# A change to a kernel

A Trainium2 kernel in Tile. Each change is traced through the code before it is run; then its result is given, and at the end why.

## The inputs

From the reference program:

~~~python
kernel_name = 'mk_seq_postln_d1_jaxref_r8_d91f28'
~~~

The reference program's inputs, by name, type and shape:

~~~text
L0_attn_x: float32 [8, 512, 256]
L0_attn_w_qkv: float32 [256, 768]
L0_attn_w_out: float32 [256, 256]
L0_ffn_gate_w: float32 [16, 256]
L0_ffn_gate_b: float32 [16]
L0_ffn_w1: float32 [16, 176, 256]
L0_ffn_b1: float32 [16, 176]
L0_ffn_w2: float32 [16, 256, 176]
L0_ffn_b2: float32 [16, 256]
L0_ffn_w3: float32 [16, 176, 256]
L0_ffn_b3: float32 [16, 176]
L0_ffn_ws1: float32 [352, 256]
L0_ffn_bs1: float32 [352]
L0_ffn_ws2: float32 [256, 352]
L0_ffn_bs2: float32 [256]
L0_ffn_ws3: float32 [352, 256]
L0_ffn_bs3: float32 [352]
~~~

## The kernel

This version passes the check below. Parts that the changes do not touch are left out, as marked.

~~~python
from contextlib import ExitStack
import concourse.bass as bass
import concourse.tile as tile
from concourse import mybir
from concourse.bass import ds, ts
from concourse.masks import make_causal_mask, make_identity
from concourse._compat import with_exitstack
F32 = mybir.dt.float32
I32 = mybir.dt.int32
AF = mybir.ActivationFunctionType
ALU = mybir.AluOpType
AX = mybir.AxisListType
ET = mybir.EngineType
PSUM = bass.MemoryType.PSUM
DRAM = bass.MemoryType.DRAM
P = 128
NEG = -1.0e30
BIG = 3.4e38
EPS = 1e-05
HD = 16
TOP_K = 6
NOWHERE = 1 << 20
GROUPS = (2, 4, 2)
SWAP = [(i + HD) % 32 for i in range(32)]
# ... lines 25 to 40 left out
):
    nc = tc.nc
    B, S, D = x.shape
    NT = S // P
    ND = D // P
    E = gate_w.shape[1]
    EH = w1.shape[1] // (E + 2)
    HC = EH // 2
    HR = E * EH
    HS = 2 * EH
    WE = 2 * 2 * EH + 2 * D
    NH = (HR + HS + P - 1) // P
    NHS = NH - HR // P
    assert D == 2 * P and S == 512 and HR % P == 0 and sum(GROUPS) == B
    def rows(j):
        return min(P, HS - j * P)
    const = ctx.enter_context(tc.tile_pool(name="const", bufs=1))
    one = ctx.enter_context(tc.tile_pool(name="one", bufs=1))
    two = ctx.enter_context(tc.tile_pool(name="two", bufs=2))
    three = ctx.enter_context(tc.tile_pool(name="three", bufs=3))
    four = ctx.enter_context(tc.tile_pool(name="four", bufs=4))
    eight = ctx.enter_context(tc.tile_pool(name="eight", bufs=8))
    ten = ctx.enter_context(tc.tile_pool(name="ten", bufs=8))
    many = ctx.enter_context(tc.tile_pool(name="many", bufs=14))
    dram = ctx.enter_context(tc.tile_pool(name="dram", bufs=1, space=DRAM))
    ps_o = ctx.enter_context(tc.tile_pool(name="ps_o", bufs=1, space=PSUM))
    ps = ctx.enter_context(tc.tile_pool(name="ps", bufs=7, space=PSUM))
    xts = {}
    def load_x(b):
        t = two.tile([P, NT, E + D], F32, tag="x", name=f"x_{b}")
        nc.sync.dma_start(out=t[:, :, E:], in_=x[b].rearrange("(t p) d -> p t d", p=P))
        xts[b] = t
    load_x(0)
    wqkv_sb = const.tile([P, ND, 3 * D], F32, name="wqkv_sb")
    nc.scalar.dma_start(out=wqkv_sb, in_=w_qkv.rearrange("(c p) n -> p c n", p=P))
    wout_sb = const.tile([P, ND, D], F32, name="wout_sb")
    nc.sync.dma_start(out=wout_sb, in_=w_out.rearrange("(c p) n -> p c n", p=P))
    gw_sb = const.tile([P, ND, E], F32, name="gw_sb")
    nc.sync.dma_start(out=gw_sb, in_=gate_w.rearrange("(c p) n -> p c n", p=P))
    gb_sb = const.tile([P, E], F32, name="gb_sb")
    nc.sync.dma_start(out=gb_sb, in_=gate_b.partition_broadcast(P))
    b1_sb = const.tile([P, NH], F32, name="b1_sb")
    nc.sync.dma_start(out=b1_sb, in_=b1)
    b3_sb = const.tile([P, NH], F32, name="b3_sb")
    nc.sync.dma_start(out=b3_sb, in_=b3)
    ws13_sb = const.tile([P, ND, 2 * HS], F32, name="ws13_sb")
    for i, w in enumerate((w1, w3)):
        nc.sync.dma_start(
            out=ws13_sb[:, :, ts(i, HS)], in_=w[:, HR:].rearrange("(c p) n -> p c n", p=P)
        )
    ws2_sb = const.tile([P, NHS, D], F32, name="ws2_sb")
# ... lines 92 to 94 left out
    LAST = rows(NHS - 1)
# ... lines 96 to 98 left out
    we_sb = const.tile([P, E * WE], F32, name="we_sb")
    wev = we_sb.rearrange("p (e n) -> p e n", e=E)
    for c in range(ND):
        for i, w in enumerate((w1, w3)):
            nc.sync.dma_start(
                out=wev[:, :, (2 * c + i) * EH : (2 * c + i + 1) * EH],
                in_=w[ts(c, P), :HR].rearrange("p (e n) -> p e n", e=E),
            )
    for c in range(2):
        nc.sync.dma_start(
            out=wev[:HC, :, 4 * EH + c * D : 4 * EH + (c + 1) * D],
            in_=w2[:HR, :].rearrange("(e c p) d -> c p e d", c=2, p=HC)[c],
        )
    nc.sync.dma_start(
        out=wev[HC : HC + 1, :, 4 * EH + D :], in_=b2[:E, :].unsqueeze(0)
    )
    ident = const.tile([P, P], F32, name="ident")
    make_identity(nc, ident)
    none = const.tile([P, E + S], F32, name="none")
    mask = none[:, E:]
    nc.gpsimd.memset(mask[:, : S - P], 0.0)
    nc.vector.memset(none[:, :E].bitcast(I32), NOWHERE)
    make_causal_mask(nc, mask[:, S - P :], NEG)
    par = const.tile([P, 2], F32, name="par")
    nc.vector.tensor_reduce(
        par, ident.rearrange("p (g s i) -> p s g i", s=2, i=HD), AX.XY, ALU.add
    )
    lower = const.tile([P, E, E], F32, name="lower")
    nc.gpsimd.memset(lower, 1.0)
    nc.gpsimd.affine_select(
        out=lower,
        in_=lower,
        pattern=[[1, E], [-1, E]],
        compare_op=ALU.is_gt,
        fill=0.0,
        base=0,
        channel_multiplier=0,
    )
    ones = const.tile([P, P], F32, name="ones")
    nc.gpsimd.memset(ones, 1.0)
    before = const.tile([P, P], F32, name="before")
    nc.gpsimd.affine_select(
        out=before,
        in_=ones,
        pattern=[[1, P]],
        compare_op=ALU.is_gt,
        fill=0.0,
        base=0,
        channel_multiplier=-1,
    )
    kio = const.tile([P, TOP_K], F32, name="kio")
    nc.gpsimd.iota(
        kio, [[1, TOP_K]], base=0, channel_multiplier=0, allow_small_or_imprecise_dtypes=True
    )
    eio = const.tile([P, E], F32, name="eio")
# ... lines 154 to 156 left out
    pio = const.tile([P, 1], F32, name="pio")
# ... lines 158 to 160 left out
    pio6 = const.tile([P, 1], F32, name="pio6")
    nc.gpsimd.iota(
        pio6, [[0, 1]], base=0, channel_multiplier=TOP_K, allow_small_or_imprecise_dtypes=True
    )
    tio = const.tile([P, NT * max(GROUPS)], F32, name="tio")
    nc.gpsimd.iota(
        tio,
        [[P, NT * max(GROUPS)]],
        base=0,
        channel_multiplier=0,
        allow_small_or_imprecise_dtypes=True,
    )
    nhalf = const.tile([P, 1], F32, name="nhalf")
    nc.gpsimd.memset(nhalf, -0.5)
    hbs1 = const.tile([P, NHS], F32, name="hbs1")
    nc.vector.tensor_scalar_mul(hbs1, b1_sb[:, HR // P :], 0.5)
    bs3_sb = b3_sb[:, HR // P :]
    v2 = const.tile([P, NT, 8, 3, HD], F32, name="v2")
    nc.gpsimd.memset(v2, 1.0)
    hTs = []
    for i in range(2):
        t = const.tile([P, 2, P], F32, tag=f"hT{i}", name=f"hT{i}")
        nc.gpsimd.memset(t, 1.0)
        hTs.append(t)
    sh_last = const.tile([P, S], F32, name="sh_last")
    nc.gpsimd.memset(sh_last, 1.0)
    flats = dram.tile([2, HR], F32, tag="flats", name="flats")
    shift = dram.tile([E, 2 * EH], F32, tag="shift", name="shift")
    def shifts():
        for i, b_sb in enumerate((b1_sb, b3_sb)):
            pt = ps.tile([HR // P, P], F32, tag="ps", name=f"bt_{i}")
            nc.tensor.transpose(pt, b_sb[:, : HR // P], ident)
            bt = two.tile([HR // P, P], F32, tag="xgT", name=f"bts_{i}")
            nc.vector.tensor_copy(bt, pt)
            nc.sync.dma_start(out=flats[i].rearrange("(j p) -> j p", p=P), in_=bt)
        later(6, load_shifts)
    def load_shifts():
        lack = ten.tile([E, 2, EH], F32, tag="eT", name="lack")
        nc.sync.dma_start(out=lack, in_=flats.rearrange("i (e n) -> e i n", e=E))
        haves = []
        for c in range(ND):
            have = four.tile([E, 2, EH], F32, tag="yg", name=f"have_{c}")
            for i, w in enumerate((w1, w3)):
                nc.sync.dma_start(
                    out=have[:, i, :],
                    in_=w[(c + 1) * P - 1, :HR].rearrange("(e n) -> e n", e=E),
                )
            haves.append(have)
        def end_shifts():
            for have in haves:
                nc.vector.tensor_sub(lack, lack, have)
            nc.vector.tensor_scalar_mul(lack, lack, 0.5)
            nc.sync.dma_start(out=shift, in_=lack.rearrange("e i n -> e (i n)"))
        later(6, end_shifts)
    def shift_weights(e):
        c = four.tile([P, 2 * EH], F32, tag="yg", name=f"shift_{e}")
        nc.sync.dma_start(out=c, in_=shift[e].partition_broadcast(P))
        w = wev[:, e, : 4 * EH].rearrange("p (c n) -> p c n", c=ND)
        c = c.unsqueeze(1).to_broadcast([P, ND, 2 * EH])
        later(2, lambda: nc.vector.tensor_add(w, w, c))
    def moments(xt, nm):
        st = four.tile([P, nc.vector.BN_STATS_DIM], F32, tag="st", name=f"st_{nm}")
        nc.vector.bn_stats(st, xt)
        mv = four.tile([P, nc.vector.BN_AGGR_DIM], F32, tag="mv", name=f"mv_{nm}")
        nc.vector.bn_aggr(mv, st)
        rstd = four.tile([P, 1], F32, tag="rstd", name=f"rstd_{nm}")
        nc.vector.tensor_scalar_add(mv[:, 1:2], mv[:, 1:2], EPS)
        with tc.high_priority(offset=300):
            nc.gpsimd.tensor_tensor(rstd, mv[:, 1:2], nhalf, ALU.pow)
        return mv, rstd
    def scale(xt, mv, rstd):
        nc.vector.tensor_scalar(xt, xt, mv[:, 0:1], rstd, ALU.subtract, ALU.mult)
    class Group:
        pass
    groups, group_of = [], {}
    for g, n in enumerate(GROUPS):
# ... lines 237 to 240 left out
        o.tiles = n * S * TOP_K // P + E - 1
        assert o.tiles <= P
        o.xs = dram.tile([(E * o.cap) + E * P, E + D], F32, tag=f"xs{g}", name=f"xs_{g}")
        o.ys = dram.tile([n * S * TOP_K, D], F32, tag=f"ys{g}", name=f"ys_{g}")
        o.acc = dram.tile([n * S, D], F32, tag=f"acc{g}", name=f"acc_{g}")
# ... lines 246 to 251 left out
    po_bank = ps_o.tile([P, ND, 2, P], F32, tag="po", name="po")
    clock = {"now": 0}
    due = {}
    def later(n, fn, last=False):
        due.setdefault(clock["now"] + n, ([], []))[last or n > 2].append(fn)
    vals = []
    for i in range(2):
        t = const.tile([P, 3, E], F32, tag=f"vals{i}", name=f"vals{i}")
        nc.gpsimd.tensor_copy(t[:, 1, :], eio)
        vals.append(t)
    def attention(b):
        grp = group_of[b]
        st = {}
        def transpose_x():
            xT = st["xT"] = one.tile([P, ND, S], F32, tag="xT", name=f"xT_{b}")
            for c in range(ND):
                tp = ps.tile([P, S], F32, tag="ps", name=f"xp_{b}_{c}")
                for t in range(NT):
                    nc.tensor.transpose(tp[:, ts(t, P)], xts[b][:, t, E + c * P : E + (c + 1) * P], ident)
                nc.scalar.copy(xT[:, c, :], tp)
        def project_qk(m):
            xT = st["xT"]
            if m == 0:
                st["qT"] = one.tile([P, ND, 2, S], F32, tag="qT", name=f"qT_{b}")
                st["kT"] = one.tile([P, ND, S], F32, tag="kT", name=f"kT_{b}")
            qT, kT = st["qT"], st["kT"]
            for w in range(2):
                pr = ps.tile([P, S], F32, tag="ps", name=f"qk_{b}_{m}_{w}")
                for c in range(ND):
                    nc.tensor.matmul(
                        pr,
                        lhsT=wqkv_sb[:, c, w * D + m * P : w * D + (m + 1) * P],
                        rhs=xT[:, c, :],
                        start=(c == 0),
                        stop=(c == ND - 1),
                    )
                if w == 0:
                    for i in range(2):
                        nc.scalar.mul(qT[:, m, i, :], pr, par[:, i : i + 1])
                else:
                    nc.scalar.copy(kT[:, m, :], pr)
        def project_v():
            xT = st["xT"]
            for t in range(NT):
                pv = ps.tile([P, D], F32, tag="ps", name=f"v_{b}_{t}")
                for c in range(ND):
                    nc.tensor.matmul(
                        pv,
                        lhsT=xT[:, c, ts(t, P)],
                        rhs=wqkv_sb[:, c, 2 * D : 3 * D],
                        start=(c == 0),
                        stop=(c == ND - 1),
                    )
                (nc.scalar.copy if t % 2 else nc.vector.tensor_copy)(
                    v2[:, t, :, ::2, :], pv.rearrange("p (g s i) -> p g s i", s=2, i=HD)
                )
        def scores(q, m, s):
            n = (q + 1) * P
            qT, kT = st["qT"], st["kT"]
            es = []
            nb = four.tile([P, 4], F32, tag="nb", name=f"nb_{b}_{q}_{m}_{s}")
            scs = []
            for r in range(4):
                sc = ps.tile([P, S], F32, tag="ps", name=f"sc_{b}_{q}_{m}_{s}_{r}")
                nc.tensor.matmul(
                    sc[:, :n],
                    lhsT=qT[ts(r, 32), m, s, ts(q, P)],
                    rhs=kT[ts(r, 32), m, :n],
                    start=True,
                    stop=True,
                )
                scs.append(sc)
            for r in range(4):
                e = eight.tile([P, S], F32, tag="e", name=f"e_{b}_{q}_{m}_{s}_{r}")
                nc.vector.tensor_tensor_reduce(
                    out=e[:, :n],
                    in0=scs[r][:, :n],
                    in1=mask[:, S - n :],
                    scale=-0.25,
                    scalar=BIG,
                    op0=ALU.add,
                    op1=ALU.min,
                    accum_out=nb[:, r : r + 1],
                )
                nc.gpsimd.tensor_scalar(
                    e[:, :n], e[:, :n], -1.0, nb[:, r : r + 1], ALU.mult, ALU.add
                )
                es.append(e)
            return es
        def turn_weights(q, m, s, es):
            eTs = []
            for k in range(q + 1):
                tp = ps.tile([P, S], F32, tag="ps", name=f"tp_{b}_{q}_{m}_{s}_{k}")
                for r in range(4):
                    nc.tensor.transpose(tp[:, ts(r, P)], es[r][:, ts(k, P)], ident)
                eT = ten.tile([P, S], F32, tag="eT", name=f"eT_{b}_{q}_{m}_{s}_{k}")
                nc.scalar.activation(eT, tp, AF.Exp)
                eTs.append(eT)
            return eTs
        def weighted_v(q, m, s, eTs, po):
            for k in range(q + 1):
                for r in range(4):
                    nc.tensor.matmul(
                        po[ts(r, 32), s, :],
                        lhsT=v2[:, k, 4 * m + r, s : s + 2, :].rearrange("p h i -> p (h i)"),
                        rhs=eTs[k][:, ts(r, P)],
                        start=(k == 0),
                        stop=(k == q),
                    )
        def normalize(q, m, po, aT):
            nm = f"{b}_{q}_{m}"
            t = []
            for i in range(2):
                a = two.tile([P, P], F32, tag=f"t{i}", name=f"t{i}_{nm}")
                nc.scalar.mul(a, po[:, i, :], par[:, 1:2])
                t.append(a)
            later(1, lambda: divide(nm, m, po, t, aT))
        def divide(nm, m, po, t, aT):
            den = one.tile([P, P], F32, tag="den", name=f"den_{nm}")
            nc.vector.scalar_tensor_tensor(
                t[0], po[:, 1, :], par[:, 0:1], t[0], ALU.mult, ALU.add
            )
            nc.vector.stream_shuffle(den, t[0], SWAP)
            nc.vector.reciprocal(den, den)
            nc.vector.scalar_tensor_tensor(
                t[1], po[:, 0, :], par[:, 0:1], t[1], ALU.mult, ALU.add
            )
            nc.vector.tensor_mul(aT[:, m, :], t[1], den)
        def finish_tokens(t, aT):
            pr = ps.tile([P, D], F32, tag="ps", name=f"pr_{b}_{t}")
            for c in range(ND):
                nc.tensor.matmul(
                    pr,
                    lhsT=aT[:, c, :],
                    rhs=wout_sb[:, c, :],
                    start=(c == 0),
                    stop=(c == ND - 1),
                )
            xt = xts[b]
            nc.vector.tensor_add(xt[:, t, E:], pr, xt[:, t, E:])
            mv, rstd = moments(xt[:, t, E:], f"a_{b}_{t}")
            later(1, lambda: scale(xt[:, t, E:], mv, rstd))
        def transpose_tokens(t):
            tp = ps.tile([P, ND, P], F32, tag="ps", name=f"x1p_{b}_{t}")
            for c in range(ND):
                nc.tensor.transpose(tp[:, c, :], xts[b][:, t, E + c * P : E + (c + 1) * P], ident)
            if t == 0:
                x1Ts[b] = one.tile([P, ND, S], F32, tag="x1T", name=f"x1T_{b}")
            nc.scalar.copy(x1Ts[b][:, :, ts(t, P)], tp)
        def gate(t):
            pl = ps.tile([P, E], F32, tag="ps", name=f"pl_{b}_{t}")
            for c in range(ND):
                nc.tensor.matmul(
                    pl,
                    lhsT=x1Ts[b][:, c, ts(t, P)],
# ... lines 407 to 411 left out
            nmx = two.tile([P, 1], F32, tag="nmx", name=f"nmx_{nm}")
            nc.vector.tensor_reduce(nmx, pl, AX.X, ALU.max, negate=True)
            later(1, lambda: exps(t, pl, nmx))
        def exps(t, pl, nmx):
            nm = f"{b}_{t}"
            ex = two.tile([P, E], F32, tag="ex", name=f"ex_{nm}")
            sm = two.tile([P, 1], F32, tag="sm", name=f"sm_{nm}")
            nc.scalar.activation(ex, pl, AF.Exp, bias=nmx[:, 0:1], accum_out=sm[:, 0:1])
            later(0, lambda: compare(t, ex, sm), last=True)
        def compare(t, ex, sm):
# ... lines 422 to 427 left out
            bi = two.tile(shp, F32, tag="bi", name=f"bi_{nm}")
# ... lines 429 to 432 left out
            gt = one.tile(shp2, F32, tag="ohc", name=f"gt_{nm}")
            eq = one.tile(shp2, F32, tag="eq", name=f"eq_{nm}")
# ... lines 435 to 440 left out
        def choose(t, gt):
            nm = f"{b}_{t}"
            shp = [P, E]
            rank = two.tile(shp, F32, tag="rank", name=f"rank_{nm}")
            nc.vector.tensor_reduce(rank, gt, AX.X, ALU.add)
            sel = two.tile(shp, F32, tag="sel", name=f"sel_{nm}")
            nc.vector.tensor_scalar(sel, rank, TOP_K - 0.5, None, ALU.is_lt)
            st["gate", t] = rank, sel
        def place(t):
# ... lines 450 to 452 left out
            cnt = ps.tile([P, 2, E], F32, tag="ps", name=f"cnt_{nm}")
            for i, w in enumerate((before, ones)):
                nc.tensor.matmul(cnt[:, i, :], lhsT=w, rhs=sel, start=True, stop=True)
            run = four.tile([P, E], F32, tag="run", name=f"run_{nm}")
# ... lines 457 to 467 left out
            oh = two.tile([P, TOP_K, E], F32, tag="oh", name=f"oh_{nm}")
# ... lines 469 to 475 left out
            all3 = one.tile(shp3, F32, tag="all3", name=f"all3_{nm}")
# ... lines 477 to 481 left out
        def keep(t, all3):
            nm = f"{b}_{t}"
            kp = two.tile([P, 3, TOP_K], F32, tag="kp", name=f"kp_{nm}")
            nc.vector.tensor_reduce(kp.rearrange("p i k -> p k i"), all3, AX.X, ALU.add)
            if t == 0:
                kept[b] = eight.tile([P, NT, TOP_K], F32, tag="kept", name=f"kept_{b}")
            nc.vector.tensor_copy(kept[b][:, t], kp[:, 2])
            idi = two.tile([P, TOP_K], I32, tag="idi", name=f"idi_{nm}")
            nc.vector.scalar_tensor_tensor(
                idi, kp[:, 1], float(grp.cap), kp[:, 0], ALU.mult, ALU.add
            )
            st["idi", t] = idi
        def send(t, k0):
            idi = st["idi", t]
            for k in (k0, k0 + 1):
                d = nc.gpsimd.indirect_dma_start(
                    out=grp.xs,
                    out_offset=bass.IndirectOffsetOnAxis(ap=idi[:, k : k + 1], axis=0),
# ... lines 500 to 506 left out
                tc.add_to_no_dep_group(key, d.ins)
        steps = [(q, m, s) for q in range(NT) for m in range(ND) for s in range(2)]
        done = {}
        def front(i):
            if i < len(steps):
                done[i] = scores(*steps[i])
        def back(i):
            add_up(i)
            if 1 <= i <= len(steps):
                done[i - 1] = turn_weights(*steps[i - 1], done[i - 1])
        def add_up(i):
            if not 0 <= i - 2 < len(steps):
                return
            q, m, s = steps[i - 2]
            if s == 0:
                done["po"] = po_bank[:, m]
            if (m, s) == (0, 0):
                done["aT"] = two.tile([P, ND, P], F32, tag="aT", name=f"aT_{b}_{q}")
            weighted_v(q, m, s, done.pop(i - 2), done["po"])
            if s == 1:
                normalize(q, m, done["po"], done["aT"])
            if (m, s) == (ND - 1, 1):
                aT = done["aT"]
                later(3, lambda: finish_tokens(q, aT))
                later(5, lambda: transpose_tokens(q))
                later(6, lambda: gate(q))
                later(10, lambda: place(q))
                for i in range(3):
                    later(13 + i, lambda i=i: send(q, 2 * i))
        first = [transpose_x, lambda: project_qk(0), lambda: project_qk(1), project_v]
        units = [
            (lambda i=i: front(i), lambda i=i: back(i)) for i in range(len(steps) + 2)
        ]
        return first, units
    def shared_units(b):
        grp = group_of[b]
        hs = {}
        def hidden(j):
            n, x1T = rows(j), x1Ts[b]
            pa = ps.tile([P, S], F32, tag="ps", name=f"pa_{b}_{j}")
            pb = ps.tile([P, S], F32, tag="ps", name=f"pb_{b}_{j}")
            for i, acc in enumerate((pa, pb)):
                for c in range(ND):
                    nc.tensor.matmul(
                        acc[:n, :],
                        lhsT=ws13_sb[:, c, i * HS + j * P : i * HS + j * P + n],
                        rhs=x1T[:, c, :],
                        start=(c == 0),
                        stop=(c == ND - 1),
                    )
            ha = ten.tile([P, S], F32, tag="eT", name=f"sha_{b}_{j}")
            nc.scalar.activation(
                ha[:n, :], pa[:n, :], AF.Identity, bias=hbs1[:n, j : j + 1], scale=0.5
            )
            h = sh_last
            if j < NHS - 1:
                h = two.tile([P, S], F32, tag="sh", name=f"sh_{b}_{j}")
            nc.scalar.activation(h[:n, :], ha[:n, :], AF.Tanh)
            hb = ten.tile([P, S], F32, tag="eT", name=f"shb_{b}_{j}")
            nc.vector.scalar_tensor_tensor(
                hb[:n, :], pb[:n, :], bs3_sb[:n, j : j + 1], ha[:n, :], ALU.add, ALU.mult
            )
            hs[j] = h
            later(
                1,
                lambda: nc.vector.scalar_tensor_tensor(
                    h[:n, :], h[:n, :], 1.0, hb[:n, :], ALU.add, ALU.mult
                ),
            )
        def collect(t):
            py = ps.tile([P, D], F32, tag="ps", name=f"spy_{b}_{t}")
            for j in range(NHS):
                n = rows(j) + (j == NHS - 1)
                nc.tensor.matmul(
                    py,
                    lhsT=hs[j][:n, ts(t, P)],
                    rhs=ws2_sb[:n, j, :],
                    start=(j == 0),
                    stop=(j == NHS - 1),
                )
            z = xts[b][:, t, E:]
            nc.vector.tensor_add(z, py, z)
            at = (b - grp.batches[0]) * S + t * P
            nc.sync.dma_start(out=grp.acc[at : at + P, :], in_=z)
        units = [lambda j=j: hidden(j) for j in range(NHS)]
        units += [lambda t=t: collect(t) for t in range(NT)]
        return units
    why = "clamped on the chip, and a count of what it counts"
    def table(grp):
        g = grp.g
        nx = NT * len(grp.batches)
        shp = [P, E, nx]
        cmp = two.tile(shp, F32, tag="xgT", name=f"cmp_{g}")
# ... lines 600 to 605 left out
        n = two.tile([P, E], F32, tag="ntile", name=f"ntile_{g}")
        nc.vector.tensor_reduce(n, cmp, AX.X, ALU.add)
        lo = two.tile([P, E, E], F32, tag="xgT", name=f"lo_{g}")
        nc.vector.tensor_mul(lo, lower, n.unsqueeze(1).to_broadcast([P, E, E]))
        first = four.tile([P, E], F32, tag="first", name=f"first_{g}")
        grp.first = first
        nc.vector.tensor_reduce(first, lo, AX.X, ALU.add)
        past = two.tile([P, E], F32, tag="past", name=f"past_{g}")
        nc.vector.tensor_add(past, first, n)
        nc.vector.tensor_scalar(past, past, pio[:, 0:1], None, ALU.is_le)
        er = two.tile([P, 2], F32, tag="er", name=f"er_{g}")
        nc.vector.tensor_reduce(er[:, 0:1], past, AX.X, ALU.add)
        nc.vector.tensor_mul(past, past, n)
        i0 = two.tile([P, 1], F32, tag="i0", name=f"i0_{g}")
# ... lines 620 to 629 left out
        grp.er = er
        ends = two.tile([1, E], I32, tag="ends", name=f"ends_{g}")
# ... lines 632 to 655 left out
    def spread(grp):
        g = grp.g
        rows_ps = []
        for i in range(2):
            pt = ps.tile([1, P], F32, tag="ps", name=f"pt_{g}_{i}")
            nc.tensor.transpose(pt, grp.er[:, i : i + 1], ident)
            ti = two.tile([1, P], I32, tag=f"ti{i}", name=f"ti_{g}_{i}")
            nc.vector.tensor_copy(ti, pt)
            rows_ps.append(ti)
        grp.te, grp.tr = rows_ps
    def expert_units(grp):
        g = grp.g
        st = {}
        def fetch(j):
            if j >= grp.tiles:
                return
            if j % 4 == 0:
                n = min(4, grp.tiles - j)
                _, st["e"] = nc.values_load_multi_w_load_instructions(
                    grp.te[0:1, j : j + n],
                    engines=[ET.PE, ET.SP],
                    min_val=0,
                    max_val=E - 1,
                    skip_runtime_bounds_check_because=why,
                )
                _, st["r"] = nc.values_load_multi_w_load_instructions(
                    grp.tr[0:1, j : j + n],
                    engines=[ET.SP],
                    min_val=0,
                    max_val=E * grp.cap + (E - 1) * P,
                    skip_runtime_bounds_check_because=why,
                )
            e, r = st["e"][j % 4], st["r"][j % 4]
            pool, tag = (eight, "e") if g == len(groups) - 1 else (three, "xg")
            xg = pool.tile([P, D], F32, tag=tag, name=f"xg_{g}_{j}")
            nc.sync.dma_start(out=xg, in_=grp.xs[ds(r, P), E:])
            at = many.tile([P, 1], F32, tag="yat", name=f"yat_{g}_{j}")
            nc.sync.dma_start(out=at, in_=grp.xs[ds(r, P), ds(e, 1)])
            st["xg", j] = xg, e
            st["at", j] = at
        def turn(j):
            if j - 2 >= grp.tiles:
                return
            tp = ps.tile([P, 4, P], F32, tag="ps", name=f"tb_{g}_{j}")
            if 0 <= j - 2 < grp.tiles:
                h, e = st["h", j - 2]
                for c in range(2):
                    nc.tensor.transpose(tp[:HC, 2 + c, :], h[:, ts(c, HC)], ident)
            if j + 1 < grp.tiles:
                xg = st["xg", j + 1][0]
                for c in range(ND):
                    nc.tensor.transpose(tp[:, c, :], xg[:, ts(c, P)], ident)
            if 0 <= j - 2 < grp.tiles:
                hT = hTs[j % 2]
                nc.scalar.copy(hT[:HC], tp[:HC, 2:, :])
                st["hT", j - 2] = hT
            if j + 1 < grp.tiles:
                xgT = two.tile([P, ND, P], F32, tag="xgT", name=f"xgT_{g}_{j}")
# ... lines 714 to 717 left out
        def up(j):
            e = st["xg", j][1]
            xgT = st["xgT", j]
            pab = ps.tile([P, 2 * EH], F32, tag="ps", name=f"pab_{g}_{j}")
            for c in range(ND):
                nc.tensor.matmul(
                    pab,
                    lhsT=xgT[:, c, :],
                    rhs=we_sb[:, ds(e * WE + c * 2 * EH, 2 * EH)],
                    start=(c == 0),
                    stop=(c == ND - 1),
                )
            h = three.tile([P, EH], F32, tag="h", name=f"h_{g}_{j}")
            nc.scalar.activation(h, pab[:, :EH], AF.Tanh, scale=0.5)
            nc.vector.scalar_tensor_tensor(h, h, 1.0, pab[:, :EH], ALU.add, ALU.mult)
            nc.vector.scalar_tensor_tensor(h, h, 0.5, pab[:, EH:], ALU.mult, ALU.mult)
            st["h", j] = h, e
        def down(j):
            if j < 0:
                return
            hT, e = st["hT", j], st["h", j][1]
            py = ps.tile([P, D], F32, tag="ps", name=f"py_{g}_{j}")
            for c in range(2):
                nc.tensor.matmul(
                    py,
                    lhsT=hT[: HC + c, c, :],
                    rhs=we_sb[: HC + c, ds(e * WE + 4 * EH + c * D, D)],
                    start=(c == 0),
                    stop=(c == 1),
                )
            y = three.tile([P, D], F32, tag="y", name=f"y_{g}_{j}")
            nc.scalar.copy(y, py)
            d = nc.gpsimd.indirect_dma_start(
                out=grp.ys,
                out_offset=bass.IndirectOffsetOnAxis(ap=st["at", j].bitcast(I32), axis=0),
                in_=y,
                in_offset=None,
                bounds_check=len(grp.batches) * S * TOP_K - 1,
                oob_is_err=False,
            )
            key = f"rows_{g}"
            tc.declare_no_dep(d.ins, group=key, reason="a token's six rows are different rows")
            tc.add_to_no_dep_group(key, d.ins)
        ahead = 6 if g == len(groups) - 1 else 3
        def start():
            for j in range(ahead):
                fetch(j)
            turn(-1)
        units = [start]
        for j in range(grp.tiles + 3):
            def unit(j=j):
                fetch(j + ahead)
                turn(j)
                if j < grp.tiles:
                    up(j)
                down(j - 3)
            units.append(unit)
        return units
    def combine_units(grp):
        tiles = [(b, t) for b in grp.batches for t in range(NT)]
        st = {}
        def load(i):
            if i >= len(tiles):
                return
            b, t = tiles[i]
            at = (b - grp.batches[0]) * S + t * P
            pool, tag = (four, "yg") if grp.g else (three, "o")
            o = pool.tile([P, D], F32, tag=tag, name=f"o_{b}_{t}")
            nc.sync.dma_start(out=o, in_=grp.acc[at : at + P, :])
            yk = []
            for k in range(0, TOP_K, 2):
                pool, tag = (ten, "eT") if grp.g else (four, "yg")
                if grp is groups[-1] and i % 2:
                    pool, tag = eight, "e"
                y2 = pool.tile([P, 2, D], F32, tag=tag, name=f"yg_{b}_{t}_{k}")
                nc.sync.dma_start(
                    out=y2,
                    in_=grp.ys[at * TOP_K : (at + P) * TOP_K, :].rearrange(
                        "(p k) d -> p k d", k=TOP_K
                    )[:, k : k + 2, :],
                )
                yk += [y2[:, 0, :], y2[:, 1, :]]
            st[i] = o, yk
        def total(i):
            b, t = tiles[i]
            o, yk = st.pop(i)
            for k, y in enumerate(yk):
                nc.vector.scalar_tensor_tensor(
                    o, y, kept[b][:, t, k : k + 1], o, ALU.mult, ALU.add
                )
            st["last", i] = o, *moments(o, f"f_{b}_{t}")
        def leave(i):
            if i < 0:
                return
            b, t = tiles[i]
            o, mv, rstd = st.pop(("last", i))
            scale(o, mv, rstd)
            nc.sync.dma_start(out=out[b, ts(t, P), :], in_=o)
        ahead = 2 if grp is groups[-1] else 1
        units = [lambda: [load(i) for i in range(ahead)]]
        for i in range(len(tiles)):
            units.append(lambda i=i: (load(i + ahead), total(i), leave(i - 1)))
        units.append(lambda: leave(len(tiles) - 1))
        return units
    parts = [attention(b) for b in range(B)]
    line, sent = [], {}
    def nothing():
        pass
    def add(fn, behind=nothing):
        line.append((fn, behind))
    for fn in parts[0][0]:
        add(fn)
    rest = []
    for b in range(B):
        own = parts[b][1]
        for i, (fn, behind) in enumerate(own[:-2]):
            if i >= 7 and rest:
                add(lambda fn=fn, also=rest.pop(0): (fn(), also()), behind)
            else:
                add(fn, behind)
        nxt = parts[b + 1][0] if b + 1 < B else [nothing] * 4
        add(lambda a=own[-2][0], c=nxt[0]: (a(), c()), own[-2][1])
        add(lambda a=own[-1][0], c=nxt[1]: (a(), c()), own[-1][1])
        sent[b] = len(line) - 1 + 15
        add(nxt[2])
# ... lines 843 to 846 left out
    for _ in range(14):
# ... lines 848 to 850 left out
    LEAD = 7
    starts = [sent[g.batches[-1]] for g in groups]
    beside = {}
    def put(at, fn):
        beside.setdefault(min(at, len(line)), []).append(fn)
    put(6, shifts)
    for e in range(E):
        put(22 + e, lambda e=e: shift_weights(e))
    for g, grp in enumerate(groups):
# ... lines 860 to 890 left out
_INS = ["x", "w_qkv", "w_out", "gate_w", "gate_b", "w1", "w3", "w2", "b1", "b3", "b2"]
def kernel(**inputs):
# ... lines 893 to 897 left out
    def units(routed, shared):
        return np.concatenate([routed.reshape(-1, d), shared]).T
    def columns(routed, shared):
        a = np.concatenate([routed.reshape(-1), shared])
        return np.pad(a, (0, -a.size % P)).reshape(-1, P).T
# ... lines 903 to 919 left out
    for name in _INS:
        a = np.ascontiguousarray(given[name])
        arrays[f"in_{name}"] = a
        args.append(
            nc.dram_tensor(
# ... lines 925 to 927 left out
    o = nc.dram_tensor("out_0", f["attn_x"].shape, F32, kind="ExternalOutput").ap()
# ... lines 929 to 933 left out
~~~

## The check

Each version is built for the chip and then run in the instruction-level simulator with its race detector on. The run must end, and the outputs must be finite and agree with the reference within bounds. A version can fail by a data race, a semaphore race, a deadlock, NaN or inf, wrong values, a read of memory that it has not written, or a refusal by the build. The simulator fills memory that was never written with NaN and refuses most reads of bytes that still belong to an earlier tile. Tile gives a tile its slot at its first write; tiles of one tag take their slots in the order in which the code first writes them, while other ready work may be reordered; a deadlock over slots is found when the kernel is built.

## Change 1, to the kernel above

~~~diff
--- before.py
+++ after.py
@@ -60,7 +60,8 @@
     three = ctx.enter_context(tc.tile_pool(name="three", bufs=3))
     four = ctx.enter_context(tc.tile_pool(name="four", bufs=4))
     eight = ctx.enter_context(tc.tile_pool(name="eight", bufs=8))
-    ten = ctx.enter_context(tc.tile_pool(name="ten", bufs=8))
+    six = ctx.enter_context(tc.tile_pool(name="six", bufs=6))
+    ten = ctx.enter_context(tc.tile_pool(name="ten", bufs=9))
     many = ctx.enter_context(tc.tile_pool(name="many", bufs=14))
     dram = ctx.enter_context(tc.tile_pool(name="dram", bufs=1, space=DRAM))
     ps_o = ctx.enter_context(tc.tile_pool(name="ps_o", bufs=1, space=PSUM))
@@ -123,6 +124,19 @@
     nc.vector.tensor_reduce(
         par, ident.rearrange("p (g s i) -> p s g i", s=2, i=HD), AX.XY, ALU.add
     )
+    row = const.tile([P, 2], F32, name="row")
+    for i in range(2):
+        nc.vector.tensor_reduce(
+            row[:, i : i + 1],
+            ident.rearrange("p (g i) -> p g i", i=2 * HD)[:, :, HD - HD * i : HD - HD * i + 1],
+            AX.XY,
+            ALU.add,
+        )
+    tops = []
+    for i in range(2):
+        t = const.tile([P, 4, 2 * HD], F32, tag=f"top{i}", name=f"top{i}")
+        nc.gpsimd.memset(t, 0.0)
+        tops.append(t)
     lower = const.tile([P, E, E], F32, name="lower")
     nc.gpsimd.memset(lower, 1.0)
     nc.gpsimd.affine_select(
@@ -182,6 +196,7 @@
         t = const.tile([P, 2, P], F32, tag=f"hT{i}", name=f"hT{i}")
         nc.gpsimd.memset(t, 1.0)
         hTs.append(t)
+    unread = const.tile([P, S], F32, name="unread")
     sh_last = const.tile([P, S], F32, name="sh_last")
     nc.gpsimd.memset(sh_last, 1.0)
     flats = dram.tile([2, HR], F32, tag="flats", name="flats")
@@ -273,7 +288,7 @@
             xT = st["xT"]
             if m == 0:
                 st["qT"] = one.tile([P, ND, 2, S], F32, tag="qT", name=f"qT_{b}")
-                st["kT"] = one.tile([P, ND, S], F32, tag="kT", name=f"kT_{b}")
+                st["kT"] = one.tile([P, ND, 2, S], F32, tag="kT", name=f"kT_{b}")
             qT, kT = st["qT"], st["kT"]
             for w in range(2):
                 pr = ps.tile([P, S], F32, tag="ps", name=f"qk_{b}_{m}_{w}")
@@ -285,11 +300,17 @@
                         start=(c == 0),
                         stop=(c == ND - 1),
                     )
-                if w == 0:
-                    for i in range(2):
+                for i in range(2):
+                    if w == 0:
                         nc.scalar.mul(qT[:, m, i, :], pr, par[:, i : i + 1])
-                else:
-                    nc.scalar.copy(kT[:, m, :], pr)
+                    else:
+                        nc.scalar.activation(
+                            kT[:, m, i, :],
+                            pr,
+                            AF.Identity,
+                            bias=row[:, i : i + 1],
+                            scale=par[:, i : i + 1],
+                        )
         def project_v():
             xT = st["xT"]
             for t in range(NT):
@@ -308,45 +329,63 @@
         def scores(q, m, s):
             n = (q + 1) * P
             qT, kT = st["qT"], st["kT"]
-            es = []
-            nb = four.tile([P, 4], F32, tag="nb", name=f"nb_{b}_{q}_{m}_{s}")
             scs = []
             for r in range(4):
                 sc = ps.tile([P, S], F32, tag="ps", name=f"sc_{b}_{q}_{m}_{s}_{r}")
                 nc.tensor.matmul(
                     sc[:, :n],
                     lhsT=qT[ts(r, 32), m, s, ts(q, P)],
-                    rhs=kT[ts(r, 32), m, :n],
+                    rhs=kT[ts(r, 32), m, s, :n],
                     start=True,
                     stop=True,
                 )
                 scs.append(sc)
+            return scs
+        def largest(q, m, s, scs):
+            n = (q + 1) * P
             for r in range(4):
-                e = eight.tile([P, S], F32, tag="e", name=f"e_{b}_{q}_{m}_{s}_{r}")
                 nc.vector.tensor_tensor_reduce(
-                    out=e[:, :n],
+                    out=unread[:, :n],
                     in0=scs[r][:, :n],
                     in1=mask[:, S - n :],
-                    scale=-0.25,
+                    scale=-1.0,
                     scalar=BIG,
                     op0=ALU.add,
                     op1=ALU.min,
-                    accum_out=nb[:, r : r + 1],
-                )
-                nc.gpsimd.tensor_scalar(
-                    e[:, :n], e[:, :n], -1.0, nb[:, r : r + 1], ALU.mult, ALU.add
-                )
-                es.append(e)
-            return es
-        def turn_weights(q, m, s, es):
-            eTs = []
-            for k in range(q + 1):
-                tp = ps.tile([P, S], F32, tag="ps", name=f"tp_{b}_{q}_{m}_{s}_{k}")
+                    accum_out=tops[s][:, r, HD - HD * s : HD - HD * s + 1],
+                )
+        def subtract(q, m, s):
+            tp = ps.tile([P, P], F32, tag="ps", name=f"top_{b}_{q}_{m}_{s}")
+            nc.tensor.transpose(tp, tops[s].rearrange("p r i -> p (r i)"), ident)
+            own = st["qT"][:, m, s, ts(q, P)]
+            nc.vector.tensor_add(own, tp, own)
+        def weights(q, m, s):
+            qT, kT = st["qT"], st["kT"]
+            eTs = {}
+            for k in (q, *range(q)):
+                sk = ps.tile([P, 4, P], F32, tag="ps", name=f"st_{b}_{q}_{m}_{s}_{k}")
                 for r in range(4):
-                    nc.tensor.transpose(tp[:, ts(r, P)], es[r][:, ts(k, P)], ident)
-                eT = ten.tile([P, S], F32, tag="eT", name=f"eT_{b}_{q}_{m}_{s}_{k}")
-                nc.scalar.activation(eT, tp, AF.Exp)
-                eTs.append(eT)
+                    nc.tensor.matmul(
+                        sk[:, r, :],
+                        lhsT=kT[ts(r, 32), m, s, ts(k, P)],
+                        rhs=qT[ts(r, 32), m, s, ts(q, P)],
+                        start=True,
+                        stop=True,
+                    )
+                eT = ten.tile([P, 4, P], F32, tag="eT", name=f"eT_{b}_{q}_{m}_{s}_{k}")
+                nc.scalar.activation(eT, sk, AF.Exp, scale=0.25)
+                if k == q:
+                    with tc.high_priority(offset=300):
+                        nc.gpsimd.affine_select(
+                            out=eT,
+                            in_=eT,
+                            pattern=[[0, 4], [1, P]],
+                            compare_op=ALU.is_ge,
+                            fill=0.0,
+                            base=0,
+                            channel_multiplier=-1,
+                        )
+                eTs[k] = eT
             return eTs
         def weighted_v(q, m, s, eTs, po):
             for k in range(q + 1):
@@ -354,7 +393,7 @@
                     nc.tensor.matmul(
                         po[ts(r, 32), s, :],
                         lhsT=v2[:, k, 4 * m + r, s : s + 2, :].rearrange("p h i -> p (h i)"),
-                        rhs=eTs[k][:, ts(r, P)],
+                        rhs=eTs[k][:, r, :],
                         start=(k == 0),
                         stop=(k == q),
                     )
@@ -371,11 +410,11 @@
             nc.vector.scalar_tensor_tensor(
                 t[0], po[:, 1, :], par[:, 0:1], t[0], ALU.mult, ALU.add
             )
+            nc.vector.scalar_tensor_tensor(
+                t[1], po[:, 0, :], par[:, 0:1], t[1], ALU.mult, ALU.add
+            )
             nc.vector.stream_shuffle(den, t[0], SWAP)
             nc.vector.reciprocal(den, den)
-            nc.vector.scalar_tensor_tensor(
-                t[1], po[:, 0, :], par[:, 0:1], t[1], ALU.mult, ALU.add
-            )
             nc.vector.tensor_mul(aT[:, m, :], t[1], den)
         def finish_tokens(t, aT):
             pr = ps.tile([P, D], F32, tag="ps", name=f"pr_{b}_{t}")
@@ -509,11 +548,15 @@
         done = {}
         def front(i):
             if i < len(steps):
-                done[i] = scores(*steps[i])
+                scs = scores(*steps[i])
+            if 1 <= i <= len(steps):
+                subtract(*steps[i - 1])
+            if i < len(steps):
+                largest(*steps[i], scs)
         def back(i):
             add_up(i)
             if 1 <= i <= len(steps):
-                done[i - 1] = turn_weights(*steps[i - 1], done[i - 1])
+                done[i - 1] = weights(*steps[i - 1])
         def add_up(i):
             if not 0 <= i - 2 < len(steps):
                 return
@@ -686,8 +729,7 @@
                     skip_runtime_bounds_check_because=why,
                 )
             e, r = st["e"][j % 4], st["r"][j % 4]
-            pool, tag = (eight, "e") if g == len(groups) - 1 else (three, "xg")
-            xg = pool.tile([P, D], F32, tag=tag, name=f"xg_{g}_{j}")
+            xg = six.tile([P, D], F32, tag="xg", name=f"xg_{g}_{j}")
             nc.sync.dma_start(out=xg, in_=grp.xs[ds(r, P), E:])
             at = many.tile([P, 1], F32, tag="yat", name=f"yat_{g}_{j}")
             nc.sync.dma_start(out=at, in_=grp.xs[ds(r, P), ds(e, 1)])
@@ -745,7 +787,7 @@
                     start=(c == 0),
                     stop=(c == 1),
                 )
-            y = three.tile([P, D], F32, tag="y", name=f"y_{g}_{j}")
+            y = six.tile([P, D], F32, tag="y", name=f"y_{g}_{j}")
             nc.scalar.copy(y, py)
             d = nc.gpsimd.indirect_dma_start(
                 out=grp.ys,
@@ -758,7 +800,7 @@
             key = f"rows_{g}"
             tc.declare_no_dep(d.ins, group=key, reason="a token's six rows are different rows")
             tc.add_to_no_dep_group(key, d.ins)
-        ahead = 6 if g == len(groups) - 1 else 3
+        ahead = 5
         def start():
             for j in range(ahead):
                 fetch(j)
@@ -787,8 +829,6 @@
             yk = []
             for k in range(0, TOP_K, 2):
                 pool, tag = (ten, "eT") if grp.g else (four, "yg")
-                if grp is groups[-1] and i % 2:
-                    pool, tag = eight, "e"
                 y2 = pool.tile([P, 2, D], F32, tag=tag, name=f"yg_{b}_{t}_{k}")
                 nc.sync.dma_start(
                     out=y2,
~~~

### Trace

1. The diff, hunk by hunk.
- Pools: new `six` (bufs 6); `ten` goes from 8 to 9.
- Constants: `row` [P,2] and `top0`/`top1` [P,4,32], zeroed by GpSimd; `unread` [P,S].
- `kT` becomes [P,ND,2,S], written as `pr*par[:,i] + row[:,i]`.
- `scores` only runs the matmuls. `largest` writes `unread` and, for each `r`, one column of `tops[s]`. `subtract` transposes `tops[s]` into a "ps" tile and adds it to `qT`.
- `weights` replaces `turn_weights`: four matmuls into one "ps" tile `sk` [P,4,P], then Exp, then `affine_select` on the diagonal block.
- `weighted_v` reads `eTs[k][:, r, :]`; `divide` moves the `t[1]` op up.
- `front` and `back` call the new functions.
- `xg` and `y` move to `six`, `ahead = 5`, and tag "e" disappears.

2. Constants. `par[:,0]` is 1 where p%32 < 16, and `par[:,1]` is its complement. For i=0 the slice is `16:17` of each 32-group, so `row[:,0]` is 1 at p%32 = 16. For i=1 it is `0:1`, so `row[:,1]` is 1 at p%32 = 0. In both cases the 1 sits on a partition that `par[:,i]` zeroes. `kT[:,m,i]` therefore holds the head's 16 rows, one row of ones, and zeros. Bias and scale are both [P,1] SBUF operands of an activation that reads PSUM, which ScalarE accepts. Both are written at the top of the kernel, before `project_qk`.

3. Values in `largest` and `subtract`. When `scores(q,m,s)` runs, row 16−16s of `qT` is still zero, so the ones row adds nothing. `scale=-1.0` with `op1=ALU.min` gives −max(score+mask), stored at `tops[s][:, r, 16-16s]`. The flat column is 32r+16−16s, and after the transpose that is the partition. It matches the ones row of `kT`. The other columns keep the memset's 0.0, so the head's rows of `own` are unchanged. In `weights` the product is k·q − max, and `scale=0.25` reproduces the old exp(0.25·(score − max)). `unread` is only written. The arithmetic holds on unmasked entries.

4. Lifetime of `tops[s]`. `front(i)` traces `scores(i)`, `subtract(i-1)`, `largest(i)`. Steps alternate s, so step 0 writes `top0`, `front(1)` reads `top0` and writes `top1`, and `front(2)` reads `top1` and rewrites `top0`. `front(16)` only subtracts step 15. Each read precedes the next rewrite in trace order, and Tile tracks the tile. Each `qT[:, m, s, ts(q,P)]` block is modified once, after its own `scores`. For batch b+1, `project_qk(0)` is traced in the front of `own[-1]` (i=17), whose back runs no `weights` because 17 > 16. The last reader, `back(16)`, belongs to the previous unit. The driver's order lies in lines 860 to 890, which are left out.

5. PSUM banks in `sk`. The tile is [P,4,P] fp32: 4·128·4 = 2048 bytes per partition, exactly one bank. The four matmuls take `lhsT=kT[ts(r, 32), ...]` and `rhs=qT[ts(r, 32), ...]`, starting at SBUF partitions 0, 32, 64 and 96 with K=32. The Trainium skill, in "TensorE: Matmul & The Clock Gate", says the row tile follows the operands' start partition and that such K=32 matmuls run concurrently. So r=0..3 are four different row tiles. Each writes M=128 partitions, all four quadrants, at columns 0–127, 128–255, 256–383 and 384–511 of the same bank.

6. Does anything order them? The Trainium skill, in "PSUM — Partial Sum Buffer", says different row tiles cannot access one bank at the same time, that software must synchronise them, and that two such writes of one tiling mode into one bank × quadrant raise a collision. The four writes go to disjoint columns, so no data dependency joins them. Two TensorE instructions under Tile get queue order only, and that does not keep row tiles apart. The changed code has no wait between them. The first case is step (0,0,0), k=0: the r=0 and r=1 matmuls of `st_0_0_0_0_0`.

7. Comparison with the other matmuls. `scores` uses the same row tiles but allocates `sc` inside the r loop, one bank each. The removed `turn_weights` put four transposes in one bank, but each used all 128 partitions, a single row tile. `weighted_v` writes `po[ts(r,32), s, :]` with full K and different column tiles, on disjoint quadrants. Only `sk` puts several row tiles in one bank × quadrant. `start=True` on all four is harmless for values, since nothing accumulates. This is a bank conflict on every trip of `weights`.

8. The diagonal block. Exp runs before the mask, on entries with key > query, where score − max can be positive. The max covers only visible keys. Overflow needs 0.25·(score − max) above about 88, a gap of some 350 in the raw score. The input scale is not printed, and with HD=16 such a gap is unlikely. `affine_select` keeps j − p ≥ 0, that is query ≥ key, and writes 0.0 elsewhere. It works on `eT` in SBUF, which GpSimd may access. In any case this follows the matmuls of step 5.

9. Slots of "ps" (7). `front(i)` holds four `sc` plus `tp`, which is five. `subtract` depends on `largest(i-1)`, which freed the previous four `sc` without needing a new slot. `tp` is released by its `tensor_add`. Each `sk` is released by its Exp. `pl` is held across a unit or so, and earlier readers do not wait on later allocations. No cycle is visible in the printed lines.

10. Slots of "eT" (9). `back(i)` consumes step i−2 in `add_up` before `weights(i-1)` allocates at most 4 tiles. The k==q tile is written first and read last by `weighted_v`, which needs all 4 live, and that fits. In `combine_units` for the last group, `ahead = 2` gives loads i, i+1 and i+2 before `total(i)`, 9 tiles, equal to `bufs=9`. Any other "eT" user alive then would be traced in the omitted driver lines. For "xg", `start` fetches 0–4 and `turn(-1)` reads tile 0. Unit j fetches j+5 while j+1..j+4 are unread, so 5 of 6 slots are needed.

11. SBUF. Removed: "e" 8·2048 = 16384, "xg" 3072, "y" 3072, "nb" 128. Added: `kT` 4096, `unread` 2048, `tops` 1024, one "eT" slot 2048, "xg" 6144, "y" 6144, `row`. That is 22656 removed against about 21540 added, so use shrinks slightly.

12. `divide`. Both `scalar_tensor_tensor` ops read `po` on VectorE, each with one PSUM tensor input. `t[1]` does not depend on `den`, so moving it changes no value.

13. Weighing. Values, space and slots close in steps 3, 10 and 11. Overflow in step 8 is only possible and comes later. The four row-tile matmuls into the single bank of `sk` occur on every schedule, first at attention step 0 of batch 0. A builder check could catch it earlier as a refusal, but the printed lines do not show one. The forecast is a PSUM bank conflict among TensorE writes in `weights`.

Verdict before the run: it fails with a data race (chance of passing: 12 in 100).

### Result

The version failed with a data race.

~~~text
PsumBankConflict: PSUM bank conflict (core 0): PE WRITE(st_0_0_0_0_0_269) and the earlier PE WRITE(st_0_0_0_0_0_269) both use PSUM bank 5, partitions 0-31, and nothing orders them: the earlier instruction is PE instruction #34 and engine PE is only synchronized with PE instructions through #33. PSUM collision: two Tensor Engine matmuls from different row tiles (stationary operands at SBUF partitions 0 and 32, tiling mode 32x128) write the same PSUM bank quadrant (partitions 0-127 and 0-127) without ordering. The PE array runs different row tiles of one tiling mode concurrently; on trn2 this is NRT error 1004 (PSUM_COLLISION) at 4 or more fp32 columns per matmul and silently wrong sums at 1-2 columns.
Prior Instruction I-270 :  PE Matmult wait:S[DVE_49]>=12 out=[dt.float32@st_0_0_0_0_0_269_set:[[512, 128], [1, 128]]] in=[dt.float32@qT_0_204_set:[[2048, 32], [1, 128]], dt.float32@kT_0_205_set:[[2048, 32], [1, 128]]] start_tensor_calc=True stop_tensor_calc=True tile_size=(32, 128) tile_position=(0, 0) 
Current Instruction I-271 :  PE Matmult out=[dt.float32@st_0_0_0_0_0_269_set+128:[[512, 128], [1, 128]]] in=[dt.float32@qT_0_204_set+65536:[[2048, 32], [1, 128]], dt.float32@kT_0_205_set+65536:[[2048, 32], [1, 128]]] start_tensor_calc=True stop_tensor_calc=True tile_size=(32, 128) tile_position=(32, 0) 
~~~

## Trying a fix

Steps 5 and 6 found it: the named writes are the r=0 and r=1 matmuls of `st_0_0_0_0_0`, I-270 and I-271, row tiles 0 and 32, both in bank 5. Each row tile needs a PSUM tile of its own; `eT` can keep its layout.

~~~diff
--- before.py
+++ after.py
@@ -364,8 +364,9 @@
             eTs = {}
             for k in (q, *range(q)):
-                sk = ps.tile([P, 4, P], F32, tag="ps", name=f"st_{b}_{q}_{m}_{s}_{k}")
+                eT = ten.tile([P, 4, P], F32, tag="eT", name=f"eT_{b}_{q}_{m}_{s}_{k}")
                 for r in range(4):
+                    sk = ps.tile([P, P], F32, tag="ps", name=f"st_{b}_{q}_{m}_{s}_{k}_{r}")
                     nc.tensor.matmul(
-                        sk[:, r, :],
+                        sk,
                         lhsT=kT[ts(r, 32), m, s, ts(k, P)],
                         rhs=qT[ts(r, 32), m, s, ts(q, P)],
@@ -373,6 +374,5 @@
                         stop=True,
                     )
-                eT = ten.tile([P, 4, P], F32, tag="eT", name=f"eT_{b}_{q}_{m}_{s}_{k}")
-                nc.scalar.activation(eT, sk, AF.Exp, scale=0.25)
+                    nc.scalar.activation(eT[:, r, :], sk, AF.Exp, scale=0.25)
                 if k == q:
                     with tc.high_priority(offset=300):
~~~

Live PSUM tiles never share a bank, and a reused bank waits for the Exp that read it, so no two row tiles meet in one. A step now passes up to 16 `sk` tiles through the 7 slots of "ps", but each is released by its own Exp. "eT" keeps its tile count and size, and SBUF does not grow. The remaining risk is a slot deadlock in left-out driver lines, or a value fault that the conflict hid; both look unlikely. Chance of passing: 82 in 100.

The patched version passed the check.

The pass confirms that one PSUM tile per row tile removes the conflict, and that its slots and values hold in the simulator; the patched version was not run on a chip. The patch cures the fault. It gives up one Exp over all four `r` per block `k` for four Exps of 128 columns each, and takes up to 16 "ps" tiles a step instead of 4. The matmuls of different row tiles may still overlap.

## Why change 1 failed

The rule is that different row tiles of one tiling mode run concurrently and may not write one bank × quadrant without synchronisation, even at disjoint columns. The message states it, and so does the Trainium skill, "PSUM — Partial Sum Buffer". Before the change, `scores` gave each `r` its own `sc`, and `turn_weights` used one row tile for its whole bank.

A chip would be harmed: at 128 fp32 columns per matmul, the message gives error 1004 (not run on a chip).

The trace in hindsight. Steps 5 and 6 decided it and hold, and step 7 rightly cleared the other matmuls. The failing run already answered step 13's doubt about a refusal: the build went through, so the slots of steps 9 and 10 gave no deadlock and step 11's space fitted. The slot counts of the patch leaned on left-out driver lines, and its pass settles them.

To carry over. When a change packs several matmul outputs into one PSUM tile, check the start partition of each `lhsT` and `rhs`. Operands sliced as `ts(r, 32)` are different row tiles. Where, in one tiling mode, their outputs would share a bank and quadrant and no wait or explicit drain orders them, give each its own PSUM tile, even where the columns are disjoint.
